# Graph network layers with learned edge masks and normalised message sums

A Trainium2 kernel in raw Bass, and a series of changes to it. Each change is traced through the code, then its result is given.

Edges are sorted into block pairs, and hot matrices of single bytes are read as FP8, so that gathers and scatters become matmuls on tables split into three BF16 parts. In `edge_masks` each row r of `each_row` gathers per group into `pre_ps[g]`, and the vector engine weighs and reduces the result into `logit`. The scalar engine applies the sigmoid, and the Pool engine makes the mask and its BF16 parts. One PSUM bank, `total_ps`, serves four users: `sum_masks` writes columns 0 to P - 1, `take_quarters` reads them, `add_quarters` writes column P, and `take` reads that column. Semaphores order them: `taken` counts the memset and each `take`, `quartered` each `sum_masks`, `summed` each `add_quarters`, and initial `sem_inc` calls give some counts a head start.

## The inputs

The reference program's inputs, by name, type and shape:

~~~text
x: float32 [6250, 64]
src: int32 [200000]
dst: int32 [200000]
L1_gnn_nb_W: float32 [3, 64, 64]
L1_gnn_nb_b: float32 [3, 64]
L1_gnn_self_W: float32 [3, 64, 64]
L1_gnn_self_b: float32 [3, 64]
L1_gnn_att1_W: float32 [3, 128, 64]
L1_gnn_att1_b: float32 [3, 64]
L1_gnn_att2_W: float32 [3, 64, 1]
L1_gnn_att2_b: float32 [3, 1]
~~~

## The kernel

This version passes the check below. Parts that the changes do not touch are left out, as marked.

~~~python
import concourse.bass as bass
from concourse import mybir
from contextlib import ExitStack, contextmanager
F32 = mybir.dt.float32
BF16 = mybir.dt.bfloat16
FP8 = mybir.dt.float8e4
I32 = mybir.dt.int32
U8 = mybir.dt.uint8
ALU = mybir.AluOpType
ACT = mybir.ActivationFunctionType
X = mybir.AxisListType.X
P = 128
PARTS = 3
CH = 8
HOT = 56
COLS = 6
GROUPS = 6
WIN = COLS * GROUPS
BLOCK_KEY = 64
RANK0 = 8
GAMMA, ZETA = -0.45, 1.05
EPS_LN, EPS_SUM, D_MAX = 1e-5, 1e-6, 10.0
# ... lines 23 to 31 left out
def hold_waits(eng, s):
    eng.sem_inc(s["passed"], 1)
def wait_count(eng, s, sem, value):
    eng.wait_ge(sem, value)
    if not isinstance(value, int):
        hold_waits(eng, s)
@contextmanager
def phase(nc, names, again=False):
    with ExitStack() as st:
        sems = {n: st.enter_context(nc.semaphore(n)) for n in names.split()}
# ... lines 42 to 57 left out
def each_row(eng, nb, row):
    row(0, 0, 1, True)
    with eng.Fori(0, (nb - 1) // 2) as i:
        row(i * 2 + 1, 1, i + 1, False)
        row(i * 2 + 2, 0, i + 2, False)
def make_plan(x, src, dst, nb_w, out, cap):
# ... lines 64 to 67 left out
    k.NB = -(-k.N // P)
    assert k.NB % 2 == 1 and k.D == 64
    k.G = max(g for g in range(1, 8) if k.NB % g == 0)
    k.NG = k.NB // k.G
# ... lines 72 to 75 left out
    k.HALF = P // 2
    assert k.NT >= WIN and k.NB < BLOCK_KEY
    return k
def allocate(nc, k, st):
    def sb(name, shape, dt):
        return st.enter_context(nc.sbuf_tensor(name, shape, dt))
    k.iota = sb("iota", [P, P], F32)
    k.pcol = sb("pcol", [P, 1], F32)
    k.pcol1 = sb("pcol1", [P, 1], F32)
    k.ident = sb("ident", [P, P], F32)
    k.identb = sb("identb", [P, P], BF16)
    k.ones = sb("ones", [P, P], F32)
    k.byte = sb("byte", [P, P // 4], F32)
    k.pack = sb("pack", [P, P // 4], BF16)
    k.pack_more = sb("pack_more", [P, P // 4], BF16)
    k.srci = sb("srci", [P, k.NT], I32)
    k.dsti = sb("dsti", [P, k.NT], I32)
    k.spill = sb("spill", [P, k.NT], F32)
    k.res = sb("res", [P, k.NB * k.D], F32)
    k.cur = sb("cur", [P, k.NB * k.D], F32)
    k.both = sb("both", [P, k.NB, 2 * k.D], F32)
    k.one, k.two = k.both[:, :, 0:k.D], k.both[:, :, k.D:2 * k.D]
    k.table_all = sb("table", [P, k.NB + 1, PARTS, 2 * k.D], BF16)
    k.table = k.table_all[:, 0:k.NB, :, :]
    k.table_s, k.table_d = k.table[:, :, :, 0:k.D], k.table[:, :, :, k.D:2 * k.D]
    k.mean = sb("mean", [P, k.NB], F32)
    k.var = sb("var", [P, k.NB], F32)
    k.root = sb("root", [P, k.NB], F32)
    k.inv = sb("inv", [P, k.NB], F32)
    k.col_spills = sb("col_spills", [1, k.NT], I32)
    k.some_spill = sb("some_spill", [1, 1], I32)
    k.spill_mask = sb("spill_mask", [P, k.NT], F32)
    names = "spill_stored picked gathered_rows placed multiplied step"
    k.spill_sems = {n: st.enter_context(nc.semaphore("spill_" + n)) for n in names.split()}
def allocate_sort(nc, k, st):
    def sb(name, shape, dt):
        return st.enter_context(nc.sbuf_tensor(name, shape, dt))
    k.key = sb("key", [P, k.NT], F32)
    k.place1 = sb("place1", [P, 2, k.NT], BF16)
# ... lines 115 to 121 left out
def constants(nc, k):
    with phase(nc, "iota_done made step") as (s, block):
        @block.gpsimd
        def _(pool):
            nc.gpsimd.iota(k.iota[:, :], [[1, P]], base=0, channel_multiplier=0,
                           allow_small_or_imprecise_dtypes=True).then_inc(s["iota_done"], 1)
            nc.gpsimd.iota(k.pcol[:, :], [[0, 1]], base=0, channel_multiplier=1,
                           allow_small_or_imprecise_dtypes=True).then_inc(s["iota_done"], 1)
        @block.vector
        def _(dve):
            dve.wait_ge(s["iota_done"], 2)
            for t in (k.ident, k.identb):
                nc.vector.tensor_scalar(t[:, :], k.iota[:, :], k.pcol[:, 0:1], None, ALU.is_equal)
            nc.vector.tensor_scalar(k.pcol1[:, :], k.pcol[:, :], 1.0, None, ALU.add)
            nc.vector.tensor_scalar(k.later[:, :], k.iota[:, :], k.pcol[:, 0:1], None, ALU.is_lt)
            nc.vector.memset(k.onesb[:, :], 1.0)
            nc.vector.memset(k.table_all[:, k.NB, :, :], 0.0)
            nc.vector.tensor_copy(k.number[:, :], k.iota[:, :])
            nc.vector.tensor_scalar(k.ranks[:, :], k.iota[:, :], float(RANK0), None, ALU.add)
            nc.vector.tensor_scalar(k.bases[:, :], k.iota[:, 0:k.NB + 2], float(BLOCK_KEY), None, ALU.mult)
            nc.vector.memset(k.rank0[:, :], float(RANK0))
            step = Chain(dve, s["step"])
            step(nc.vector.tensor_scalar(k.byte[:, :], k.iota[:, 0:P // 4], -4.0, k.pcol[:, 0:1], ALU.mult, ALU.add))
            step(nc.vector.tensor_scalar(k.pack[:, :], k.byte[:, :], 0.0, float(HOT), ALU.is_equal, ALU.mult))
            for t in range(1, 4):
                step(nc.vector.tensor_scalar(k.pack_more[:, :], k.byte[:, :], float(t), float(HOT) * 256.0 ** t,
                                             ALU.is_equal, ALU.mult))
                step(nc.vector.tensor_tensor(k.pack[:, :], k.pack[:, :], k.pack_more[:, :], ALU.add))
            nc.vector.memset(k.ones[:, :], 1.0).then_inc(s["made"], 1)
            dve.wait_ge(s["made"], 1)
def load_inputs(nc, k, src, dst, x):
    whole = k.N // P
# ... lines 154 to 157 left out
    with ExitStack() as st:
        def sb(name, shape, dt):
            return st.enter_context(nc.sbuf_tensor(name, shape, dt))
# ... lines 161 to 167 left out
        turn_ps = [[st.enter_context(nc.psum_tensor(f"end_ps{e}_{i}", [P, 4, P], F32)) for i in range(-(-tiles // 4))]
                   for e in range(2)]
        with phase(nc, "padded loaded rows_padded rows_loaded converted turned taken counted step") as (s, block):
            @block.sync
            def _(sp):
# ... lines 173 to 191 left out
            def _(pe):
# ... lines 193 to 197 left out
                pe.wait_ge(s["counted"], 1)
                pe.wait_ge(s["taken"], 1)
                nc.tensor.matmul(turn_ps[0][0][0:1, 0, 0:k.NB], k.ones[:, 0:1], sooner_n[:, :], start=True, stop=True)\
                    .then_inc(s["counted"], 1)
            @block.vector
            def _(dve):
# ... lines 204 to 216 left out
                for e, ends in enumerate((k.srci, k.dsti)):
                    dve.wait_ge(s["turned"], e + 1)
                    for i, t in enumerate(turn_ps[e]):
                        z = min(4 * P, k.NT - i * 4 * P)
                        move = nc.vector.tensor_copy(ends[:, i * 4 * P:i * 4 * P + z],
                                                     t[:, :, :].rearrange("p j q -> p (j q)")[:, 0:z])
                    move.then_inc(s["taken"], 1)
                    dve.wait_ge(s["taken"], e + 1)
                    step(nc.vector.tensor_single_scalar(blk[e][:, :], ends[:, :], 7, ALU.logical_shift_right))
                    inner = raw_f[e][:, :, :].rearrange("p j q -> p (j q)")[:, 0:k.NT].bitcast(I32)
# ... lines 227 to 237 left out
def sort_edges(nc, k):
    NB, NBP, HALF = k.NB, k.NBP, k.HALF
    with ExitStack() as st:
        def sb(name, shape, dt):
            return st.enter_context(nc.sbuf_tensor(name, shape, dt))
        def ps(name, shape, dt=F32):
            return st.enter_context(nc.psum_tensor(name, shape, dt))
# ... lines 245 to 286 left out
                def row(c, b, nth, first):
                    pool.sem_clear(s["pool_step"])
                    step = Chain(pool, s["pool_step"])
                    wait_count(pool, s, s["twins_ready"], c + 3)
                    fetch_key(c + 2, b)
                    wait_count(pool, s, s["values_ready"], c + 2)
                    wait_count(pool, s, s["places_wide"], c + 2)
                    fetch_places(c + 1, 1 - b)
                    if not first:
                        note_spills(c - 1, 1 - b, step)
# ... lines 297 to 345 left out
                def row(c, b, nth, first):
                    add_ranks(c, b)
                    count_sooner(c + 1, 1 - b)
                    if not first:
                        scatter(c - 1, 1 - b)
# ... lines 351 to 375 left out
                def row(c, b, nth, first):
                    act.wait_ge(s["ranked"], c + 3)
                    act.wait_ge(s["spread"], c + 1)
                    act.wait_ge(s["noted"], c + 1)
                    nc.scalar.activation(rank_few[:, b, :], rank_ps[b][:, :], ACT.Copy)
                    nc.scalar.activation(rank_wide[:, b, :, :], rank_ps[b][:, :].unsqueeze(2).to_broadcast([P, WIN, P]),
                                         ACT.Copy).then_inc(s["ranks_wide"], 1)
                    take_prefix(c + 1, 1 - b)
                    widen_blocks(c + 2, b)
                    widen_places(c + 1, 1 - b)
                    if not first:
                        take_bins(c - 1, 1 - b, nth if b == 1 else nth - 1)
# ... lines 388 to 398 left out
                def row(c, b, nth, first):
                    wait_count(sp, s, s["bins_ready"], c + 3)
                    sp.dma_start(k.slots_dram[:, bass.ds(c, 1), :].rearrange("r c e -> r (c e)"), bins[:, b, :])\
                        .then_inc(stored[b], 16)
# ... lines 403 to 446 left out
                def row(c, b, nth, first):
                    pick_ranks(c, b)
                    pick_blocks(c + 1, 1 - b)
                    if not first:
                        spread_out(c - 1, 1 - b)
                    set_values(c, b)
# ... lines 453 to 460 left out
def nodes(k, t):
    return t[:, :].rearrange("p (b d) -> p b d", d=k.D)
def split3(k, step, table, rows, rest):
    step(step.eng.tensor_copy(table[:, :, 0, :], rows))
    step(step.eng.tensor_tensor(rest, rows, table[:, :, 0, :], ALU.subtract))
# ... lines 466 to 496 left out
def count_spills(nc, k):
    spans = [(a, min(a + 512, k.NT)) for a in range(0, k.NT, 512)]
    with ExitStack() as st:
        col_ps = [st.enter_context(nc.psum_tensor(f"col_ps{i}", [P, 512], F32)) for i in range(len(spans))]
        all_f = st.enter_context(nc.sbuf_tensor("all_f", [1, len(spans)], F32))
        with phase(nc, "summed step") as (s, block):
            @block.tensor
            def _(pe):
                for i, (a, z) in enumerate(spans):
                    last = nc.tensor.matmul(col_ps[i][:, 0:z - a], k.ones[:, :], k.spill[:, a:z], start=True, stop=True)
                last.then_inc(s["summed"], 1)
            @block.vector
            def _(dve):
                step = Chain(dve, s["step"])
                dve.wait_ge(s["summed"], 1)
                for i, (a, z) in enumerate(spans):
                    dve.tensor_copy(k.col_spills[:, a:z], col_ps[i][0:1, 0:z - a])
# ... lines 514 to 517 left out
def spilled_edges(nc, k, stored, gathers, by, acc, width, stage):
    NB, D = k.NB, k.D
# ... lines 520 to 522 left out
    with nc.If(spilled > 0):
        with spill_phase(nc, k) as (s, block):
            @block.sync
            def _(sp):
                for rows, table in stored:
                    sp.dma_start(table.rearrange("(b p) d -> p b d", p=P), rows).then_inc(s["spill_stored"], 16)
                sp.wait_ge(s["spill_stored"], 16 * len(stored))
            for engine in (block.gpsimd, block.tensor, block.scalar, block.vector):
# ... lines 531 to 536 left out
def spilled_column(nc, k, t, gathers, by, acc, width, stage, group, n):
    NB, D = k.NB, k.D
    with ExitStack() as st:
        def sb(name, shape, dt):
            return st.enter_context(nc.sbuf_tensor(name + "_" + stage, shape, dt))
# ... lines 542 to 549 left out
        total_ps = [st.enter_context(nc.psum_tensor(f"sp_ps{i}_{stage}", [P, group, width], F32)) for i in range(n)]
        with spill_phase(nc, k) as (s, block):
            block.sync(idle)
            @block.gpsimd
            def _(pool):
                pool.wait_ge(s["picked"], 1)
                for i, (table, _e) in enumerate(gathers):
                    pool.indirect_dma_start(out=row[:, i, :], out_offset=None, in_=table,
                                            in_offset=bass.IndirectOffsetOnAxis(ap=index[:, i:i + 1], axis=0),
                                            bounds_check=NB * P - 1, oob_is_err=False).then_inc(s["gathered_rows"], 16)
            @block.tensor
            def _(pe):
                pe.wait_ge(s["placed"], 1)
                for i in range(n):
                    last = pe.matmul(total_ps[i][:, :, :], place[:, :], spread[:, i * group:(i + 1) * group, :],
                                     start=True, stop=True)
                last.then_inc(s["multiplied"], 1)
            @block.scalar
            def _(act):
                if stage == "masks":
                    act.wait_ge(s["multiplied"], 1)
                    act.activation(logit[:, :], logit[:, :], ACT.Sigmoid, bias=k.b3[:, 0:1]).then_inc(s["multiplied"], 1)
            @block.vector
            def _(dve):
# ... lines 574 to 602 left out
                dve.sem_inc(s["placed"], 1)
                dve.wait_ge(s["multiplied"], summed)
                for i in range(n):
                    part, share = acc[:, i * group:(i + 1) * group, :], total_ps[i][:, :, :]
# ... lines 607 to 612 left out
def build_and_sum(nc, k):
    NB, G, NG, D = k.NB, k.G, k.NG, k.D
    Q = NB * NG
    WORDS = P // 4
    with ExitStack() as st:
        def sb(name, shape, dt):
            return st.enter_context(nc.sbuf_tensor(name, shape, dt))
        def ps(name, shape, dt=F32):
            return st.enter_context(nc.psum_tensor(name, shape, dt))
# ... lines 622 to 629 left out
        with phase(nc, "passed hotT turned hot_ready counted counts_ready "
# ... lines 631 to 635 left out
                def row(r, b, nth, first):
                    for g in range(NG):
                        if not first:
                            wait_count(pool, s, s["hotT"], (r - 1) * NG + g + 1)
                        for e in range(2):
                            tile = k.slots_dram[bass.ds(r + e * k.HALF, 1), g * G:(g + 1) * G, :]
                            pool.dma_start(places[:, g, e, :], tile.rearrange("r c e -> (r c e)").partition_broadcast(P))\
                                .then_inc(places_in[g], 16)
# ... lines 644 to 646 left out
                def row(r, b, nth, first):
                    for g in range(NG):
                        q = r * NG + g
                        wait_count(sp, s, s["hotT"], q + 1)
                        wait_count(sp, s, s["hot_ready"], q + 1)
                        sp.dma_start(k.hot_dram[bass.ds(r, 1), :, g, :, :].rearrange("r p a b -> (r p) a b"),
                                     hot[:, g, 0:3, :]).then_inc(stored[g], 16)
# ... lines 654 to 657 left out
            def _(pe):
# ... lines 659 to 681 left out
                def add_up(q, r, g, b):
# ... lines 683 to 685 left out
                    for j in range(G):
                        for part in range(PARTS):
                            last = nc.tensor.matmul(sum_ps[:, j, :], counts[:, (b + g) % 2, j, :],
                                                    rows[:, b, part * D:(part + 1) * D],
                                                    start=part == 0, stop=part == PARTS - 1)
                    last.then_inc(s["summed"], 1)
                def row(r, b, nth, first):
                    for g in range(NG):
                        turn(r, g, b, first)
                        if g >= 1:
                            count(r * NG + g - 1, g - 1, b, first)
                        elif not first:
                            count(r * NG - 1, NG - 1, 1 - b)
                        if g >= 2:
                            add_up(r * NG + g - 2, r, g - 2, b)
                        elif not first:
                            add_up(r * NG + g - 2, r - 1, NG + g - 2, 1 - b)
# ... lines 703 to 712 left out
                def row(r, b, nth, first):
                    for g in range(NG):
                        act.wait_ge(s["turned"], r * NG + g + 1)
                        if not first:
                            act.wait_ge(stored[g], r * 16)
                            act.wait_ge(s["counted"], (r - 1) * NG + g + 1)
                        nc.scalar.activation(hot[:, g, 2:4, :].rearrange("p a e -> p (a e)").bitcast(I32),
                                             word_ps[(b + g) % 2][:, :, :, :].rearrange("p a j w -> p (a j w)"),
                                             ACT.Copy).then_inc(s["hot_ready"], 1)
                        if g == 0:
                            nc.scalar.activation(rows[:, b, :].rearrange("p (a d) -> p a d", d=D),
                                                 k.table_s[:, bass.ds(r, 1), :, :].rearrange("p r a d -> p (r a) d"),
                                                 ACT.Copy).then_inc(s["rows_ready"], 1)
                        if g >= 1:
                            take_counts(r * NG + g - 1, g - 1, b)
                        elif not first:
                            take_counts(r * NG - 1, NG - 1, 1 - b)
# ... lines 730 to 732 left out
            def _(dve):
# ... lines 734 to 736 left out
                def add_in(q, g):
                    dve.wait_ge(s["summed"], q + 1)
                    dve.tensor_tensor(sums[:, g * G:(g + 1) * G, :], sums[:, g * G:(g + 1) * G, :], sum_ps[:, :, :],
                                      ALU.add).then_inc(s["added"], 1)
                def row(r, b, nth, first):
                    for g in range(NG):
                        dve.wait_ge(places_in[g], r * 32 + 32)
                        if not first:
                            dve.wait_ge(stored[g], r * 16)
                        dve.tensor_scalar(hot[:, g, 0:2, :], places[:, g, :, :], k.pcol1[:, 0:1],
                                          float(HOT), ALU.is_equal, ALU.mult).then_inc(s["hotT"], 1)
                        if g >= 3:
                            add_in(r * NG + g - 3, g - 3)
                        elif not first:
                            add_in(r * NG + g - 3, NG + g - 3)
# ... lines 752 to 759 left out
        def _(dve):
            step = Chain(dve, s["step"])
            step(dve.tensor_tensor(nodes(k, k.res), nodes(k, k.res), k.one, ALU.add))
            normalise(k, s, step, nodes(k, k.res), nodes(k, k.cur), k.one)
def allocate_layers(nc, k, st):
    def sb(name, shape, dt):
        return st.enter_context(nc.sbuf_tensor(name, shape, dt))
# ... lines 767 to 775 left out
def node_products(nc, k, l, w):
    D, NB, BLK = k.D, k.NB, 4
    spans = [(a, min(a + BLK, NB)) for a in range(0, NB, BLK)]
    n = len(spans)
    with ExitStack() as st:
        def sb(name, shape, dt):
            return st.enter_context(nc.sbuf_tensor(name, shape, dt))
        def ps(name, shape, dt=F32):
            return st.enter_context(nc.psum_tensor(name, shape, dt))
# ... lines 785 to 790 left out
        with phase(nc, "cleared weights turned curT_ready hidden hid_ready attended taken first_ready rest_ready second_ready third_ready res_added", again=True) as (s, block):
# ... lines 792 to 812 left out
            def _(pe):
# ... lines 814 to 829 left out
                def attend(m):
                    a, z = spans[m]
                    pe.wait_ge(s["hid_ready"], m + 1)
                    if m >= 2:
                        pe.wait_ge(s["taken"], m - 1)
                    for j in range(z - a):
                        last = nc.tensor.matmul(att_ps[m % 2][:, j, :], hid[:, m % 2, j * P:(j + 1) * P], k.w2[:, :],
# ... lines 837 to 877 left out
            def _(dve):
# ... lines 879 to 882 left out
                for m in range(n + 1):
                    if m < n:
                        a, z = spans[m]
                        dve.wait_ge(s["attended"], m + 1)
                        dve.tensor_tensor(k.both[:, a:z, :], att_ps[m % 2][:, 0:z - a, :],
                                          k.b2[:, :].unsqueeze(1).to_broadcast([P, z - a, 2 * D]), ALU.add)\
                            .then_inc(s["taken"], 1)
                    if m >= 1:
                        u, v = spans[m - 1]
                        left = rest[:, (m - 1) % 4, 0:v - u, :]
                        dve.wait_ge(s["rest_ready"], m)
                        dve.tensor_copy(k.table[:, u:v, 1, :], left).then_inc(s["second_ready"], 1)
                    if m < n:
                        dve.wait_ge(s["taken"], m + 1)
                        dve.tensor_copy(k.table[:, a:z, 0, :], k.both[:, a:z, :]).then_inc(s["first_ready"], 1)
                    if m >= 1:
                        dve.wait_ge(s["second_ready"], m)
                        dve.tensor_tensor(k.table[:, u:v, 2, :], left, k.table[:, u:v, 1, :], ALU.subtract)\
                            .then_inc(s["third_ready"], 1)
                dve.wait_ge(s["third_ready"], n)
def edge_masks(nc, k):
    NB, G, NG, D = k.NB, k.G, k.NG, k.D
    SUMS_AT = max(0, NG - 3)
    ADD_AT = min(1, SUMS_AT)
    with ExitStack() as st:
        def sb(name, shape, dt):
            return st.enter_context(nc.sbuf_tensor(name, shape, dt))
        def ps(name, shape, dt=F32):
            return st.enter_context(nc.psum_tensor(name, shape, dt))
        hotT = sb("hotT_a", [P, 2, NG, 2, G * P], U8)
        hot = sb("hot_a", [P, 2, NG, G * P], U8)
        rows = sb("rows_a", [P, 2, PARTS * D], BF16)
        weighed = sb("weighed", [P, 2, G, D], F32)
        logit = sb("logit", [P, 2, NB], F32)
        gate = sb("gate", [P, 2, NB], F32)
        fresh = sb("fresh", [P, NB], F32)
        parts = sb("parts", [P, NB, PARTS], BF16)
        pre_ps = [ps(f"pre_ps{g}", [P, 8, D]) for g in range(NG)]
        quarters = sb("quarters", [P, P], F32)
        quarter_parts = sb("quarter_parts", [P, PARTS, P], BF16)
        unit = sb("unit", [P, 1], BF16)
        total_ps = ps("total_ps", [P, 512])
        sems = " ".join([f"in{b}_{g}" for b in range(2) for g in range(NG)] + ["src_in0", "src_in1"])
        with phase(nc, "passed rows_ready gathered weigh logits gated parts_ready quartered quarters_taken quarters_ready summed taken "
                       "pool_step "
                       + sems, again=True) as (s, block):
            loaded = [[s[f"in{b}_{g}"] for g in range(NG)] for b in range(2)]
            src_loaded = [s["src_in0"], s["src_in1"]]
            @block.sync
            def _(sp):
                def row(r, b, nth, first):
                    tiles = k.hot_dram[bass.ds(r, 1), :, :, :, :].rearrange("r p g a b -> (r p) g a b")
                    for g in range(NG):
                        if not first:
                            wait_count(sp, s, s["gathered"], (r - 1) * NG + g + 1)
                        sp.dma_start(hotT[:, b, g, :, :], tiles[:, g, 0:2, :]).then_inc(loaded[b][g], 16)
                    wait_count(sp, s, s["quartered"], r + 1)
                    sp.dma_start(hot[:, b, :, :], tiles[:, :, 2, :]).then_inc(src_loaded[b], 16)
                each_row(sp, NB, row)
            @block.tensor
            def _(pe):
                pe.sem_inc(s["quartered"], 2)
                pe.sem_inc(s["gathered"], NG)
                def gather(q, r, g, b, nth):
                    pe.wait_ge(loaded[b][g], nth * 16)
                    pe.wait_ge(s["weigh"], q + 1)
                    if g == 0:
                        pe.wait_ge(s["rows_ready"], r + 1)
                    hold_waits(pe, s)
                    for j in range(G):
                        d = (g * G + j)
                        for end in range(2):
                            for part in range(PARTS):
                                table = rows[:, b, part * D:(part + 1) * D] if end == 0 else k.table_d[:, d, part, :]
                                last = nc.tensor.matmul(pre_ps[g][:, j, :], hotT[:, b, g, end, j * P:(j + 1) * P].bitcast(FP8),
                                                        table, start=end + part == 0, stop=end == 1 and part == 2)
                    last.then_inc(s["gathered"], 1)
                def sum_masks(r, b, nth):
                    pe.wait_ge(src_loaded[b], nth * 16)
                    pe.wait_ge(s["parts_ready"], r + 1)
                    pe.wait_ge(s["taken"], r + 2)
                    hold_waits(pe, s)
                    for g in range(NG):
                        for j in range(G):
                            t = g * G + j
                            at = 32 * (t % 4)
                            last = nc.tensor.matmul(total_ps[at:at + PARTS, 0:P], parts[:, t, :],
                                                    hot[:, b, g, j * P:(j + 1) * P].bitcast(FP8), start=t < 4,
                                                    stop=t >= NB - 4, tile_position=(0, at), skip_group_check=True)
                    last.then_inc(s["quartered"], 1)
                def add_quarters(next_but_one):
                    pe.wait_ge(s["quarters_ready"], next_but_one)
                    pe.wait_ge(s["taken"], next_but_one)
                    hold_waits(pe, s)
                    for part in range(PARTS):
                        last = nc.tensor.matmul(total_ps[:, P:P + 1], quarter_parts[:, part, :], unit[:, :],
                                                start=part == 0, stop=part == PARTS - 1)
                    last.then_inc(s["summed"], 1)
                def row(r, b, nth, first):
                    for g in range(NG):
                        gather(r * NG + g, r, g, b, nth)
                        if g == ADD_AT and not first:
                            add_quarters(r)
                        if g == SUMS_AT and not first:
                            sum_masks(r - 1, 1 - b, nth if b == 1 else nth - 1)
                each_row(pe, NB, row)
                add_quarters(NB)
                sum_masks(NB - 1, 0, NB // 2 + 1)
                add_quarters(NB + 1)
            @block.scalar
            def _(act):
                def take_quarters(r):
                    act.wait_ge(s["quartered"], r + 3)
                    act.wait_ge(s["summed"], r + 1)
                    nc.scalar.activation(quarter_parts[:, 0, :], total_ps[:, 0:P], ACT.Copy)
                    nc.scalar.activation(quarters[:, :], total_ps[:, 0:P], ACT.Copy).then_inc(s["quarters_taken"], 1)
                def gates(r, b):
                    act.wait_ge(s["logits"], r * NG + NG)
                    nc.scalar.activation(gate[:, b, :], logit[:, b, :], ACT.Sigmoid, bias=k.b3[:, 0:1])\
                        .then_inc(s["gated"], 1)
                def fetch_rows(r, b):
                    nc.scalar.activation(rows[:, b, :].rearrange("p (a d) -> p a d", d=D),
                                         k.table_all[:, bass.ds(r, 1), :, 0:D].rearrange("p r a d -> p (r a) d"),
                                         ACT.Copy).then_inc(s["rows_ready"], 1)
                def row(r, b, nth, first):
                    if first:
                        fetch_rows(0, 0)
                        fetch_rows(1, 1)
                    else:
                        gates(r - 1, 1 - b)
                        act.wait_ge(s["gathered"], (r + 1) * NG)
                        fetch_rows(r + 1, 1 - b)
                        take_quarters(r - 1)
                each_row(act, NB, row)
                gates(NB - 1, 0)
                take_quarters(NB - 1)
            @block.gpsimd
            def _(pool):
                def row(r, b, nth, first):
                    pool.sem_clear(s["pool_step"])
                    step = Chain(pool, s["pool_step"])
                    wait_count(pool, s, s["gated"], r + 1)
                    step(pool.tensor_scalar(fresh[:, :], gate[:, b, :], ZETA - GAMMA, GAMMA, ALU.mult, ALU.add))
                    step(pool.tensor_scalar(fresh[:, :], fresh[:, :], 0.0, 1.0, ALU.max, ALU.min))
                    pool.tensor_copy(k.mask[:, bass.ds(r * NB, NB)], fresh[:, :])
                    step(pool.tensor_copy(parts[:, :, 0], fresh[:, :]))
                    step(pool.tensor_tensor(fresh[:, :], fresh[:, :], parts[:, :, 0], ALU.subtract))
                    step(pool.tensor_copy(parts[:, :, 1], fresh[:, :]))
                    step(pool.tensor_tensor(fresh[:, :], fresh[:, :], parts[:, :, 1], ALU.subtract))
                    step(pool.tensor_copy(parts[:, :, 2], fresh[:, :]))
                    pool.sem_inc(s["parts_ready"], 1)
                    wait_count(pool, s, s["quarters_taken"], r + 1)
                    step(pool.tensor_tensor(quarters[:, :], quarters[:, :], quarter_parts[:, 0, :], ALU.subtract))
                    step(pool.tensor_copy(quarter_parts[:, 1, :], quarters[:, :]))
                    step(pool.tensor_tensor(quarter_parts[:, 2, :], quarters[:, :], quarter_parts[:, 1, :], ALU.subtract))
                    pool.sem_inc(s["quarters_ready"], 1)
                each_row(pool, NB, row)
            @block.vector
            def _(dve):
                dve.sem_inc(s["weigh"], NG)
                dve.memset(unit[:, :], 1.0)
                dve.memset(quarter_parts[:, :, :], 0.0).then_inc(s["quarters_ready"], 1)
                dve.memset(total_ps[:, 0:P], 0.0).then_inc(s["taken"], 1)
                def reduce(q, g, b):
                    dve.wait_ge(s["weigh"], q + NG + 1)
                    dve.tensor_reduce(logit[:, b, g * G:(g + 1) * G], weighed[:, (b + g) % 2, :, :], X, ALU.add)\
                        .then_inc(s["logits"], 1)
                def take(next_but_one):
                    dve.wait_ge(s["summed"], next_but_one)
                    dve.tensor_copy(k.sums_from[:, bass.ds(next_but_one - 1, 1)], total_ps[:, P:P + 1])\
                        .then_inc(s["taken"], 1)
                def row(r, b, nth, first):
                    for g in range(NG):
                        q = r * NG + g
                        if not (first and g < 2):
                            dve.wait_ge(s["logits"], q - 1)
                        dve.wait_ge(s["gathered"], q + NG + 1)
                        dve.scalar_tensor_tensor(weighed[:, (b + g) % 2, :, :], pre_ps[g][:, 0:G, :], 0.0,
                                                 k.w3[:, :].unsqueeze(1).to_broadcast([P, G, D]),
                                                 ALU.max, ALU.mult).then_inc(s["weigh"], 1)
                        if g >= 1:
                            reduce(q - 1, g - 1, b)
                        elif not first:
                            reduce(q - 1, NG - 1, 1 - b)
                        if g == ADD_AT + 1 and not first:
                            take(r)
                each_row(dve, NB, row)
                reduce(NB * NG - 1, NG - 1, 0)
                take(NB)
                take(NB + 1)
                dve.wait_ge(s["taken"], NB + 2)
def scale_rows(nc, k):
    with phase(nc, "value_ready root_ready step", again=True) as (s, block):
        block.scalar(sqrt_on_act(nc, k, s))
        @block.vector
        def _(dve):
            step = Chain(dve, s["step"])
            dve.tensor_scalar(k.var[:, :], k.sums[:, :], EPS_SUM, None, ALU.add).then_inc(s["value_ready"], 1)
            inverse_root(s, step, k.var[:, :], k.root[:, :], k.inv[:, :], k.mean[:, :])
            step(dve.tensor_scalar(k.inv[:, :], k.inv[:, :], 0.0, D_MAX, ALU.max, ALU.min))
            step(dve.tensor_tensor(k.one, nodes(k, k.cur),
                                   k.inv[:, :].unsqueeze(2).to_broadcast([P, k.NB, k.D]), ALU.mult))
            split3(k, step, k.table_d, k.one, k.two)
def sum_messages(nc, k):
    NB, G, NG, D = k.NB, k.G, k.NG, k.D
    Q = NB * NG
    LATE = min(5, NG - 1)
    LOW = min(4, G - 1)
    with ExitStack() as st:
        def sb(name, shape, dt):
            return st.enter_context(nc.sbuf_tensor(name, shape, dt))
        def ps(name, shape, dt=F32):
            return st.enter_context(nc.psum_tensor(name, shape, dt))
        hot = sb("hot_b", [P, 2, NG, 2, G * P], U8)
        message = sb("message", [P, NG, G, PARTS, D], F32)
        total = sb("total", [P, 2, D], F32)
        low_ps = [ps(f"low_ps{i}", [P, 8, D]) for i in range(3)]
        high_ps = [ps(f"high_ps{i}", [P, 8, D]) for i in range(3)]
        sum_ps = [ps(f"sum_ps{i}", [P, PARTS * D]) for i in range(2)]
        top = message[:, :, :, :, :].bitcast(BF16).rearrange("p g j c (d two) -> p g j c d two", two=2)
        sems = " ".join([f"in{b}_{g}" for b in range(2) for g in range(NG)])
        with phase(nc, "passed gathered low_scaled high_scaled rest_ready third_ready added taken row_done "
                       + sems, again=True) as (s, block):
            loaded = [[s[f"in{b}_{g}"] for g in range(NG)] for b in range(2)]
            def late(r, g, b, by, first, do):
                if g >= by:
                    do(r * NG + g - by, r, g - by, b)
                elif not first:
                    do(r * NG + g - by, r - 1, NG + g - by, 1 - b)
            @block.sync
            def _(sp):
                def row(r, b, nth, first):
                    for g in range(NG):
                        if not first:
                            wait_count(sp, s, s["added"], (r - 1) * NG + g + 1)
                        sp.dma_start(hot[:, b, g, :, :],
                                     k.hot_dram[bass.ds(r, 1), :, g, 1:3, :].rearrange("r p a b -> (r p) a b"))\
                            .then_inc(loaded[b][g], 16)
                each_row(sp, NB, row)
            @block.tensor
            def _(pe):
                pe.sem_inc(s["added"], NG)
                def gather(q, r, g, b, nth):
# ... lines 1126 to 1130 left out
                    for j in range(G):
                        for part in range(PARTS):
                            rows = low_ps[(b * NG + g) % 3][:, j, :] if j < LOW else high_ps[(b * NG + g) % 3][:, j - LOW, :]
                            last = nc.tensor.matmul(rows, hot[:, b, g, 0, j * P:(j + 1) * P].bitcast(FP8),
                                                    k.table_d[:, g * G + j, part, :],
                                                    start=part == 0, stop=part == PARTS - 1)
                    last.then_inc(s["gathered"], 1)
                def add_up(q, r, g, b):
                    pe.wait_ge(s["third_ready"], q + 1)
                    if g == 0:
                        pe.wait_ge(s["taken"], r + 1)
                    hold_waits(pe, s)
                    for j in range(G):
# ... lines 1144 to 1147 left out
                def row(r, b, nth, first):
                    for g in range(NG):
                        gather(r * NG + g, r, g, b, nth)
                        late(r, g, b, LATE, first, add_up)
# ... lines 1152 to 1155 left out
            def _(act):
                act.sem_inc(s["row_done"], 2)
                act.sem_inc(s["high_scaled"], 3)
                def finish(r, b):
                    act.wait_ge(s["taken"], r + 3)
                    nc.scalar.activation(k.cur[:, bass.ds(r * D, D)], total[:, b, :], ACT.Copy, scale=k.inv[:, bass.ds(r, 1)])\
                        .then_inc(s["row_done"], 1)
                def row(r, b, nth, first):
                    for g in range(NG):
                        q = r * NG + g
                        act.wait_ge(s["gathered"], q + 1)
                        if not first:
                            act.wait_ge(s["added"], q + 1)
                        for j in range(LOW, G):
                            last = nc.scalar.activation(message[:, g, j, 0, :], high_ps[(b * NG + g) % 3][:, j - LOW, :],
                                                        ACT.Copy, scale=k.mask[:, bass.ds(r * NB + g * G + j, 1)])
                        last.then_inc(s["high_scaled"], 1)
                    if not first:
                        finish(r - 1, 1 - b)
# ... lines 1175 to 1178 left out
            def _(pool):
                def row(r, b, nth, first):
                    for g in range(NG):
                        q = r * NG + g
                        pool.wait_ge(s["low_scaled"], q + 4)
                        pool.wait_ge(s["high_scaled"], q + 4)
                        pool.tensor_tensor(message[:, g, :, 1, :], message[:, g, :, 0, :], top[:, g, :, 0, :, 1],
                                           ALU.subtract).then_inc(s["rest_ready"], 1)
                each_row(pool, NB, row)
            @block.vector
            def _(dve):
                dve.sem_inc(s["low_scaled"], 3)
                dve.sem_inc(s["taken"], 2)
                def third(q, r, g, b):
                    dve.wait_ge(s["rest_ready"], q + 1)
                    dve.tensor_tensor(message[:, g, :, 2, :], message[:, g, :, 1, :], top[:, g, :, 1, :, 1],
                                      ALU.subtract).then_inc(s["third_ready"], 1)
                def take(r, b):
                    dve.wait_ge(s["row_done"], r + 1)
                    dve.wait_ge(s["added"], (r + 1) * NG + NG)
                    dve.tensor_reduce(total[:, b, :], sum_ps[b][:, :].rearrange("p (c d) -> p d c", d=D), X, ALU.add)\
                        .then_inc(s["taken"], 1)
                def row(r, b, nth, first):
                    for g in range(NG):
                        q = r * NG + g
                        dve.wait_ge(s["gathered"], q + 1)
                        if not first:
                            dve.wait_ge(s["added"], q + 1)
                        dve.tensor_tensor(message[:, g, 0:LOW, 0, :], low_ps[(b * NG + g) % 3][:, 0:LOW, :],
                                          k.mask[:, bass.ds(r * NB + g * G, LOW)].unsqueeze(2).to_broadcast([P, LOW, D]),
                                          ALU.mult).then_inc(s["low_scaled"], 1)
                        late(r, g, b, 2, first, third)
                        if g == NG - 1 and not first:
                            take(r - 1, 1 - b)
# ... lines 1213 to 1216 left out
def store(nc, k, out):
    whole = k.N // P
    with phase(nc, "stored summed") as (s, block):
        @block.vector
        def _(dve):
            dve.tensor_tensor(k.res[:, :], k.res[:, :], k.cur[:, :], ALU.add).then_inc(s["summed"], 1)
        @block.sync
        def _(sp):
            sp.wait_ge(s["summed"], 1)
            sp.dma_start(out[0:whole * P, :].rearrange("(b p) d -> p b d", p=P),
                         nodes(k, k.res)[:, 0:whole, :]).then_inc(s["stored"], 16)
# ... lines 1228 to 1230 left out
def gnn(nc, x, src, dst, nb_w, nb_b, self_w, self_b, att1_w, att1_b, att2_w, att2_b, out, cap=P):
# ... lines 1232 to 1235 left out
    k.slots_dram = nc.dram_tensor("slots_scratch", [2 * k.HALF, k.NB, P], U8).ap()
    k.hot_dram = nc.dram_tensor("hot_scratch", [k.NB, P, k.NG, 3, k.G * P], U8).ap()
    k.rows_a_dram = nc.dram_tensor("rows_a_scratch", [k.NB * P, k.D], F32).ap()
    k.rows_b_dram = nc.dram_tensor("rows_b_scratch", [k.NB * P, k.D], F32).ap()
# ... lines 1240 to 1261 left out
_INS = ["x", "src", "dst", "L1_gnn_nb_W", "L1_gnn_nb_b", "L1_gnn_self_W", "L1_gnn_self_b",
        "L1_gnn_att1_W", "L1_gnn_att1_b", "L1_gnn_att2_W", "L1_gnn_att2_b"]
def kernel(**inputs):
# ... lines 1265 to 1270 left out
    for name in _INS:
        a = _np.ascontiguousarray(inputs[name])
        arrays[f"in_{name}"] = a
        args.append(nc.dram_tensor(f"in_{name}", a.shape, _mybir.dt.from_np(a.dtype), kind="ExternalInput").ap())
    shape = inputs["x"].shape
    args.append(nc.dram_tensor("out_0", shape, _mybir.dt.float32, kind="ExternalOutput").ap())
# ... lines 1277 to 1280 left out
~~~

## The check

Each version is built for the chip and then run in the instruction-level simulator with its race detector on. The run must end, and the outputs must be finite and agree with the reference within bounds. A version can fail by a data race (a PSUM bank conflict among them), a semaphore race, a deadlock, NaN or inf, wrong values, a read of memory that it has not written, or a refusal by the build. The simulator fills memory that was never written with NaN and refuses most reads of bytes that still belong to an earlier tile.

## Change 1, to the kernel above

~~~diff
--- before.py
+++ after.py
@@ -95,8 +95,7 @@
     k.cur = sb("cur", [P, k.NB * k.D], F32)
     k.both = sb("both", [P, k.NB, 2 * k.D], F32)
     k.one, k.two = k.both[:, :, 0:k.D], k.both[:, :, k.D:2 * k.D]
-    k.table_all = sb("table", [P, k.NB + 1, PARTS, 2 * k.D], BF16)
-    k.table = k.table_all[:, 0:k.NB, :, :]
+    k.table = sb("table", [P, k.NB, PARTS, 2 * k.D], BF16)
     k.table_s, k.table_d = k.table[:, :, :, 0:k.D], k.table[:, :, :, k.D:2 * k.D]
     k.mean = sb("mean", [P, k.NB], F32)
     k.var = sb("var", [P, k.NB], F32)
@@ -135,7 +134,6 @@
             nc.vector.tensor_scalar(k.pcol1[:, :], k.pcol[:, :], 1.0, None, ALU.add)
             nc.vector.tensor_scalar(k.later[:, :], k.iota[:, :], k.pcol[:, 0:1], None, ALU.is_lt)
             nc.vector.memset(k.onesb[:, :], 1.0)
-            nc.vector.memset(k.table_all[:, k.NB, :, :], 0.0)
             nc.vector.tensor_copy(k.number[:, :], k.iota[:, :])
             nc.vector.tensor_scalar(k.ranks[:, :], k.iota[:, :], float(RANK0), None, ALU.add)
             nc.vector.tensor_scalar(k.bases[:, :], k.iota[:, 0:k.NB + 2], float(BLOCK_KEY), None, ALU.mult)
@@ -960,7 +958,6 @@
                 def sum_masks(r, b, nth):
                     pe.wait_ge(src_loaded[b], nth * 16)
                     pe.wait_ge(s["parts_ready"], r + 1)
-                    pe.wait_ge(s["taken"], r + 2)
                     hold_waits(pe, s)
                     for g in range(NG):
                         for j in range(G):
@@ -1000,18 +997,14 @@
                     act.wait_ge(s["logits"], r * NG + NG)
                     nc.scalar.activation(gate[:, b, :], logit[:, b, :], ACT.Sigmoid, bias=k.b3[:, 0:1])\
                         .then_inc(s["gated"], 1)
-                def fetch_rows(r, b):
+                def row(r, b, nth, first):
+                    if not first:
+                        act.wait_ge(s["gathered"], r * NG)
                     nc.scalar.activation(rows[:, b, :].rearrange("p (a d) -> p a d", d=D),
-                                         k.table_all[:, bass.ds(r, 1), :, 0:D].rearrange("p r a d -> p (r a) d"),
+                                         k.table_s[:, bass.ds(r, 1), :, :].rearrange("p r a d -> p (r a) d"),
                                          ACT.Copy).then_inc(s["rows_ready"], 1)
-                def row(r, b, nth, first):
-                    if first:
-                        fetch_rows(0, 0)
-                        fetch_rows(1, 1)
-                    else:
+                    if not first:
                         gates(r - 1, 1 - b)
-                        act.wait_ge(s["gathered"], (r + 1) * NG)
-                        fetch_rows(r + 1, 1 - b)
                         take_quarters(r - 1)
                 each_row(act, NB, row)
                 gates(NB - 1, 0)
@@ -1064,8 +1057,8 @@
                             reduce(q - 1, g - 1, b)
                         elif not first:
                             reduce(q - 1, NG - 1, 1 - b)
-                        if g == ADD_AT + 1 and not first:
-                            take(r)
+                    if not first:
+                        take(r)
                 each_row(dve, NB, row)
                 reduce(NB * NG - 1, NG - 1, 0)
                 take(NB)
~~~

The change drops the extra block of `k.table`, fetches each row's `rows` in its own turn, removes the wait on `taken` from `sum_masks`, and moves `take(r)` to the end of the vector row. Two things are to be checked: whether `fetch_rows`' replacement fills `rows` only after the gathers two rows back, and whether `take` never reads `total_ps` while `sum_masks` writes that bank.

`pe.sem_inc(s["gathered"], NG)` opens that count at `NG`, so `act.wait_ge(s["gathered"], r * NG)` asks for (r - 1) * NG gathers, all those of rows 0 to r - 2. Half `b` of `rows` was last read in row r - 2, so the copy comes after its readers.

`take(r)` now follows the multiply that waits for the row's last gather. That gather stands behind `sum_masks(r - 1, ...)`, and matmuls complete in program order, so inside the rows these two stay apart. In the tail no gather follows `sum_masks(NB - 1, 0, ...)`, and `take(NB)` waits only for `summed`: a second fault, reached after all rows.

A third user collides sooner. In row 1 `take_quarters(0)` starts once `sum_masks(0)` has brought `quartered` to 3, and reads `total_ps[:, 0:P]` twice. `take(1)` needs the row's gathers and `summed` at 1; `quarters_taken` feeds neither. Both engines can read this single bank together, which the Trainium skill's PSUM page calls a collision that can corrupt the data read.

Verdict: it fails with a data race.

Result: the version failed with a data race.

~~~text
PsumBankConflict: PSUM bank conflict (core 0): DVE READ(total_ps) and the earlier Activation READ(total_ps) both use PSUM bank 7, partitions 0-31, and nothing orders them: the earlier instruction is Activation instruction #1066 and engine DVE is only synchronized with Activation instructions through #1064. Two engines may not access one 2048-byte PSUM bank within the same 32-partition quadrant at the same time, reads included and whether or not their bytes overlap (here partitions 0-127 on Activation and 0-127 on DVE): the bank is one single-ported RAM per partition and the hardware does not arbitrate. On trn2 the NEFF runs to completion and NRT reports TRAINIUM_NC_ERROR_TYPE_PSUM_COLLISION (NRT_EXEC_COMPLETED_WITH_ERR, code 1004), a colliding read can return corrupted data and a colliding Activation or DVE write is mostly dropped; measured for every pairing of a PE write, an Activation read or write and a DVE read or write in one block, clean across quadrants and across banks. Order the two with a semaphore wait, or put them on different banks. (neuron-cc's scheduler fences such pairs, in a pass concourse does not run; Tile serializes the accesses to each PSUM bank.)
[cut]
~~~

## Change 2, to the kernel above

~~~diff
--- before.py
+++ after.py
@@ -95,8 +95,7 @@
     k.cur = sb("cur", [P, k.NB * k.D], F32)
     k.both = sb("both", [P, k.NB, 2 * k.D], F32)
     k.one, k.two = k.both[:, :, 0:k.D], k.both[:, :, k.D:2 * k.D]
-    k.table_all = sb("table", [P, k.NB + 1, PARTS, 2 * k.D], BF16)
-    k.table = k.table_all[:, 0:k.NB, :, :]
+    k.table = sb("table", [P, k.NB, PARTS, 2 * k.D], BF16)
     k.table_s, k.table_d = k.table[:, :, :, 0:k.D], k.table[:, :, :, k.D:2 * k.D]
     k.mean = sb("mean", [P, k.NB], F32)
     k.var = sb("var", [P, k.NB], F32)
@@ -135,7 +134,6 @@
             nc.vector.tensor_scalar(k.pcol1[:, :], k.pcol[:, :], 1.0, None, ALU.add)
             nc.vector.tensor_scalar(k.later[:, :], k.iota[:, :], k.pcol[:, 0:1], None, ALU.is_lt)
             nc.vector.memset(k.onesb[:, :], 1.0)
-            nc.vector.memset(k.table_all[:, k.NB, :, :], 0.0)
             nc.vector.tensor_copy(k.number[:, :], k.iota[:, :])
             nc.vector.tensor_scalar(k.ranks[:, :], k.iota[:, :], float(RANK0), None, ALU.add)
             nc.vector.tensor_scalar(k.bases[:, :], k.iota[:, 0:k.NB + 2], float(BLOCK_KEY), None, ALU.mult)
@@ -1000,18 +998,14 @@
                     act.wait_ge(s["logits"], r * NG + NG)
                     nc.scalar.activation(gate[:, b, :], logit[:, b, :], ACT.Sigmoid, bias=k.b3[:, 0:1])\
                         .then_inc(s["gated"], 1)
-                def fetch_rows(r, b):
+                def row(r, b, nth, first):
+                    if not first:
+                        act.wait_ge(s["gathered"], r * NG)
                     nc.scalar.activation(rows[:, b, :].rearrange("p (a d) -> p a d", d=D),
-                                         k.table_all[:, bass.ds(r, 1), :, 0:D].rearrange("p r a d -> p (r a) d"),
+                                         k.table_s[:, bass.ds(r, 1), :, :].rearrange("p r a d -> p (r a) d"),
                                          ACT.Copy).then_inc(s["rows_ready"], 1)
-                def row(r, b, nth, first):
-                    if first:
-                        fetch_rows(0, 0)
-                        fetch_rows(1, 1)
-                    else:
+                    if not first:
                         gates(r - 1, 1 - b)
-                        act.wait_ge(s["gathered"], (r + 1) * NG)
-                        fetch_rows(r + 1, 1 - b)
                         take_quarters(r - 1)
                 each_row(act, NB, row)
                 gates(NB - 1, 0)
~~~

The change drops the extra zeroed block of `k.table` and has the scalar engine copy row `r` into `rows` at the start of turn `r`, instead of one row ahead. Two things are to be checked: whether `gathered` at `r * NG` covers the last reads of the `rows` half being overwritten, and whether the waits joining `rows_ready`, `gates`, `take_quarters` and `gather` form no cycle.

`pe.sem_inc(s["gathered"], NG)` puts `gathered` at `NG` before any gather, so `r * NG` is reached when (r - 1) * NG gathers are complete, those of rows 0 to r - 2. Row r fills half `b`, last read in row r - 2; for r = 1 half 1 has had no reader. Each turn raises `rows_ready` once, and `gather` waits for r + 1, so it reads the new copy.

In turn r the copy needs only those gathers and the end of the scalar engine's turn r - 1. It releases `gather` at g = 0; the multiply after it lets the last reduce of row r - 1 bring `logits` to r * NG, which frees `gates(r - 1, 1 - b)` and so `parts_ready` at r. `add_quarters(r)` needs `quarters_ready` at r, which follows `take_quarters(r - 2)` in turn r - 1, and `take(r - 1)`. Then `take(r)` makes `taken` r + 1, `sum_masks(r - 1)` makes `quartered` 2 + r, and `take_quarters(r - 1)` closes the turn. Every wait points to an earlier step.

Verdict: it passes the check.

Result: the version passed the check.

## Change 3, on top of change 2

~~~diff
--- before.py
+++ after.py
@@ -958,7 +958,6 @@
                 def sum_masks(r, b, nth):
                     pe.wait_ge(src_loaded[b], nth * 16)
                     pe.wait_ge(s["parts_ready"], r + 1)
-                    pe.wait_ge(s["taken"], r + 2)
                     hold_waits(pe, s)
                     for g in range(NG):
                         for j in range(G):
~~~

The change removes the wait on `taken` from `sum_masks`, leaving its waits on `src_loaded` and `parts_ready`. Two things are to be checked: whether the remaining waits keep the matmuls of `sum_masks` from writing the bank of `total_ps` while `take` reads column `P`, and whether `take_quarters` and the initial memset are finished with `total_ps[:, 0:P]` before `sum_masks` writes it.

In turn r the tensor engine issues `add_quarters(r)` and later `sum_masks(r - 1, ...)`. The first waits for `taken` at r, which counts the memset and the takes up to `take(r - 1)`. The second now waits for `parts_ready` at r, which goes back through `gates(r - 1, 1 - b)` to `logits` at r * NG. The vector engine reaches that count with its reduce at g = 0 of turn r. Its `take(r)` comes at `g == ADD_AT + 1`, after that reduce, and `weigh` in `gather` reaches back only to row r - 1. So in row 1 `sum_masks(0)` can write `total_ps` while `take(1)` reads column P: `[P, 512]` of F32 is one 2048-byte bank, and the Trainium skill's PSUM page makes that a collision even at disjoint columns.

The other order holds: `add_quarters(r)` waits for `quarters_ready` at r, behind `take_quarters(r - 2)`, and for the memset through `taken`. A second fault, `take_quarters(r - 1)` reading beside `take(r)`, needs `sum_masks(r - 1)` complete, so the matmul collides first.

Verdict: it fails with a data race.

Result: the version failed with a data race.

~~~text
PsumBankConflict: PSUM bank conflict (core 0): PE WRITE(total_ps) and the earlier DVE READ(total_ps) both use PSUM bank 7, partitions 0-31, and nothing orders them: the earlier instruction is DVE instruction #1397 and engine PE is only synchronized with DVE instructions through #1392. Two engines may not access one 2048-byte PSUM bank within the same 32-partition quadrant at the same time, reads included and whether or not their bytes overlap (here partitions 0-127 on DVE and 0-2 on PE): the bank is one single-ported RAM per partition and the hardware does not arbitrate. On trn2 the NEFF runs to completion and NRT reports TRAINIUM_NC_ERROR_TYPE_PSUM_COLLISION (NRT_EXEC_COMPLETED_WITH_ERR, code 1004), a colliding read can return corrupted data and a colliding Activation or DVE write is mostly dropped; measured for every pairing of a PE write, an Activation read or write and a DVE read or write in one block, clean across quadrants and across banks. Order the two with a semaphore wait, or put them on different banks. (neuron-cc's scheduler fences such pairs, in a pass concourse does not run; Tile serializes the accesses to each PSUM bank.)
[cut]
~~~
